# A change to a kernel

A Trainium2 kernel in raw Bass. Each change is traced through the code before it is run; then its result is given, and at the end why.

## The inputs

From the reference program:

~~~python
kernel_name = 'mk_gnn_preln_d4_gnn_r16_a83d61'
~~~

The reference program's inputs, by name, type and shape:

~~~text
x: float32 [3125, 128]
src: int32 [50000]
dst: int32 [50000]
edge_weight: float32 [50000]
L0_gnn_W0: float32 [128, 64]
L0_gnn_b0: float32 [64]
L0_gnn_W1: float32 [128, 64]
L0_gnn_b1: float32 [64]
L0_gnn_fc0: float32 [64, 1]
L0_gnn_bf0: float32 [1]
L0_gnn_fc1: float32 [64, 1]
L0_gnn_bf1: float32 [1]
L1_gnn_W_lin: float32 [128, 128]
L1_gnn_b_lin: float32 [128]
L1_gnn_W_att: float32 [256, 4]
L1_gnn_b_att: float32 [4]
L2_gnn_Wq1: float32 [128, 512]
L2_gnn_bq1: float32 [512]
L2_gnn_Wk1: float32 [128, 512]
L2_gnn_bk1: float32 [512]
L2_gnn_Wv1: float32 [128, 512]
L2_gnn_bv1: float32 [512]
L2_gnn_Ws1: float32 [128, 512]
L2_gnn_bs1: float32 [512]
L2_gnn_Wq2: float32 [512, 256]
L2_gnn_bq2: float32 [256]
L2_gnn_Wk2: float32 [512, 256]
L2_gnn_bk2: float32 [256]
L2_gnn_Wv2: float32 [512, 256]
L2_gnn_bv2: float32 [256]
L2_gnn_Ws2: float32 [512, 128]
L2_gnn_bs2: float32 [128]
L3_gnn_ln_gamma: float32 [128]
L3_gnn_ln_beta: float32 [128]
L3_gnn_W: float32 [128, 256]
L3_gnn_b: float32 [128]
~~~

## The kernel

This version passes the check below. Parts that the changes do not touch are left out, as marked.

~~~python
import concourse.bass as bass
from concourse import mybir
from contextlib import ExitStack
class Steps:
    def __init__(self, eng, sem, i, per, first=0):
        self.eng, self.sem, self.start, self.per, self.n = eng, sem, i * per + first, per, 0
    def did(self, ins):
        self.n += 1
        ins.then_inc(self.sem, 1)
    def link(self, ins):
        self.did(ins)
        self.eng.wait_ge(self.sem, self.start + self.n)
    def end(self):
        assert self.n == self.per, (self.n, self.per)
def gnn_stack(nc, a, out):
# ... lines 16 to 19 left out
    P, F = 128, 128
# ... lines 21 to 24 left out
    NP = NB * P
    J = 400
# ... lines 27 to 32 left out
    U = S4 * HU
# ... lines 34 to 38 left out
    CH = NB // CB
    CN = CB * P
    BIG = float(2.0 ** 120)
    NG = J // HU
    NS = 5
# ... lines 44 to 49 left out
    assert 0 < EP <= P and P * JM + EP * HU == E and CH * CB == NB and NG % NS == 0 and NG % 2 == 0 and G * U >= (E + NB * (P - 1)) // P
    ctx = ExitStack()
    with ctx:
# ... lines 53 to 64 left out
        t_v0 = dram("t_v0", [NP, F])
        t_v1 = dram("t_v1", [NP, 65])
        t_xl = dram("t_xl", [NP, 140])
        t_h2 = dram("t_h2", [NP, F])
        t_kv = dram("t_kv", [NP, 512])
        t_h3 = dram("t_h3", [NP, F])
# ... lines 71 to 73 left out
        acc = sb("acc", [P, NB, 512])
# ... lines 75 to 101 left out
        accf = acc[:, :, :].rearrange("p a b -> p (a b)")
        bigf = big[:, :, :].rearrange("p a b -> p (a b)")
        ring = carve(0, [U, F])
        ring140 = carve(0, [U, 140])
# ... lines 106 to 178 left out
        sc_idx = sb("sc_idx", [P, NS * HU], i32)
        sc_rec = [sb("sc_rec_s", [P, NS * HU, RW[0]]), sb("sc_rec_d", [P, NS * HU, RW[1]])]
# ... lines 181 to 212 left out
        psum_blocks = psf[:, 0:NP].rearrange("p (b f) -> p b f", f=P)
# ... lines 214 to 277 left out
        s_sc = [sem(f"scattered{k}") for k in range(NS)]
        s_cp = sem("scatter_slots_filled")
        s_scd = sem("scatter_order_done")
        s_gate = sem("gate")
        s_rec = sem("rec_back")
# ... lines 283 to 300 left out
        for stage, per in (("n0", NLN), ("n4", 2)):
# ... lines 302 to 306 left out
        def ph(name):
            if name not in made:
                made[name] = sem(name)
            return made[name]
        rounds = {n: r for r, n in enumerate(("L0h1", "L0h2", "L1C", "L2A", "L2D", "L3"))}
        rel_rounds = {n: r for r, n in enumerate(("L1", "L1C", "L2A", "L2D"))}
        EARLIER = {"L0h2": 1, "L3": 2, "L2D": 1}
        SHARED = {"L0h1": "sum", "L0h2": "sum", "L3": "sum", "L2A": "dot", "L2D": "dot"}
        HALVES = G * S4
        RING = {"L0h2": 0, "L1C": HALVES, "L2A": 2 * HALVES, "L2C": 3 * HALVES, "L2D": 4 * HALVES + XH, "L2F": 5 * HALVES + XH}
        CLOSED = {"L0h1": 1, "L0h2": 2, "L1C": 3, "L2F": 4, "L3": 5}
        KEPT = {"L0h1": 1, "L1C": 2, "L2C": 3}
        SCORED = {"L1": 1, "L2A": 2, "L2D": 3}
        BANKS = [range(b, min(b + 4, NB)) for b in range(0, NB, 4)]
        NBK = len(BANKS)
        TURNED = {"n0": 0, "n1": CH + 1, "n2": CH + NBK + 2, "n3": 2 * CH + NBK + 3, "n4": 3 * CH + NBK + 4}
        ROOTS = {"n0": 0, "statistics": CH}
        NORMED = {"n1": 0, "n2": NB, "n3": 2 * NB, "n3b": 3 * NB}
        VARS = {"n1": 0, "n2": 1, "n3": 2, "n3b": 3}
        HT = {"n0": 0, "n1": CH, "n2": CH + NBK, "n3b": 2 * CH + NBK, "n4": 3 * CH + NBK}
        MM = {"n0": 0, "n1": CH + 1, "n3": CH + NBK + 1, "n4": 2 * CH + NBK + 1}
        STORED = {"n0": 0, "n2": CH + 1, "n2b": 2 * CH + 2}
        FILLED = {"n2": 0, "n2b": CH, "n3": 2 * CH}
        ROWS = {"n0": 0, "n2": 16 * CH, "n2b": 32 * CH, "n3": 48 * CH}
        FREE = {"n2": 1, "n2b": 2, "n3": 3}
        ROOTD = float(F) ** -0.5
        SORTED = {"keys_ready": 1, "degrees": 2, "bases": 3, "ends": 4}
        SENT = [NG // NS - (h == NS - 1) for h in range(NS)]
        VALUES = [2 * SENT[g] * HU * 16 + CB * 16 for g in range(NS)]
        assert NS == CH
# ... lines 337 to 347 left out
        def copied(i, h):
            return (2 * (NG // 2) if h < 2 else 2 * G) * 16 + (i + 1) * 16
# ... lines 350 to 384 left out
        def _(sp):
# ... lines 386 to 394 left out
            def key_rows(o):
                sp.wait_ge(ph("keyT_written"), 16 * o + 16)
                with sp.Fori(0, NG // 2) as i:
                    for s in (0, 1):
                        sp.wait_ge(ph("key_rows_used"), o * NG + i * 2 + s + 1)
# ... lines 400 to 417 left out
                   (wk1, a["L2_gnn_Wk1"]), (w3, a["L3_gnn_W"]), (wq1[:, :], a["L2_gnn_Wq1"]), (wv1[:, :], a["L2_gnn_Wv1"]), (ws1[:, :], a["L2_gnn_Ws1"]),
                   (rows3[:, 0, :], a["L3_gnn_ln_gamma"].partition_broadcast(P)),
                   (rows3[:, 1, :], a["L3_gnn_ln_beta"].partition_broadcast(P)),
                   (rows3[:, 2, :], a["L3_gnn_b"].partition_broadcast(P)),
                   (rows3[:, 3, :], a["L1_gnn_b_lin"].partition_broadcast(P))]
            for h in range(4):
                wts.append((wkT[:, h, 128:129], a["L2_gnn_bk1"][h * F:(h + 1) * F].rearrange("(f a) -> f a", a=1)))
                wts.append((bq1T[:, h:h + 1], a["L2_gnn_bq1"][h * F:(h + 1) * F].rearrange("(f a) -> f a", a=1)))
                wts.append((bs1T[:, h:h + 1], a["L2_gnn_bs1"][h * F:(h + 1) * F].rearrange("(f a) -> f a", a=1)))
                for n in (h, 4 + h, 8 + h):
                    wts.append((bv4[n:n + 1, h, :], a["L2_gnn_bv1"][h * F:(h + 1) * F].rearrange("(a f) -> a f", a=1)))
            assert len(wts) == NWT
            for dst_t, w in wts:
                sp.dma_start(dst_t, w).then_inc(s_wt, 16)
            key_rows(0)
            with sp.Fori(0, CH) as i:
                sp.wait_ge(ph("n0_evac"), i + 2)
                sp.dma_start(table_rows(t_v0, i), vs).then_inc(ph("node_rows"), 16)
                sp.wait_ge(ph("node_rows"), ROWS["n0"] + i * 16 + 16)
                sp.sem_inc(ph("node_stored"), 1)
            key_rows_out(1)
            key_rows(1)
            def records_back(o):
                sp.wait_ge(s_scd, o + 1)
                sp.dma_start(rec[o][:, :, :].rearrange("p t w -> p (t w)"),
                             rec_dram[o].rearrange("(p t) w -> p (t w)", p=P)[:, 0:T * RW[o]]).then_inc(s_rec, 16)
            def rel_rows_out(o):
                sp.wait_ge(s_rele, 2 if o == 0 else 3)
                sp.dma_start(relT_dram[o].rearrange("(q r) e -> r q e", q=4), relTs[0:TQ, :, :]).then_inc(s_relw, 16)
                if o == 0:
                    sp.dma_start(dloT_dram.rearrange("(q r) e -> r q e", q=4), dloTs[0:TQ, :, :]).then_inc(s_relw, 16)
            def rel_rows(name, o):
                used = ph("rel_used")
                if name == "L1":
                    sp.sem_inc(used, 2)
                with sp.Fori(0, G) as i:
                    for h in range(S4):
                        sp.wait_ge(used, rel_rounds[name] * G * S4 + half_no(i, h) + 1)
                        rows_h = relT_dram[o][tiles_of(i, h), :].rearrange("t e -> (t e)")
                        sp.dma_start(relB[:, h % 2, :], rows_h.partition_broadcast(P)).then_inc(s_relB[h % 2], 16)
                        if name == "L1":
                            dlo_h = dloT_dram[tiles_of(i, h), :].rearrange("t e -> (t e)")
# ... lines 460 to 466 stand in the diff
            sp.wait_ge(s_relw, 32)
            rel_rows("L1", 0)
            sp.wait_ge(ph("scored"), SCORED["L1"])
            sp.dma_start(pos_dram.rearrange("(r x) f -> r (x f)", x=XR), shown[0:TQ, :, :].rearrange("p x f -> p (x f)")).then_inc(ph("pos_written"), 16)
            records_back(1)
            rel_rows_out(1)
            for g in range(NS):
                sp.wait_ge(s_sc[g], VALUES[g])
                sp.dma_start(table_rows(t_xl, g)[:, :, F:F + 12], node1[:, g * CB:(g + 1) * CB, 0:12]).then_inc(ph("xl_table"), 16)
            sp.wait_ge(s_relw, 48)
            rel_rows("L1C", 1)
            sp.wait_ge(ph("kept"), KEPT["L1C"])
            for i in range(CH):
                sp.wait_ge(ph("node_filled"), FILLED["n2"] + i + 1)
                sp.dma_start(table_rows(t_h2, i), h_all[:, i * CB:(i + 1) * CB, :]).then_inc(ph("node_rows"), 16)
                sp.wait_ge(ph("node_rows"), ROWS["n2"] + i * 16 + 16)
                sp.sem_inc(ph("node_stored"), 1)
            def rel_row_l2a(i, h):
                sp.wait_ge(ph("rel_used"), rel_rounds["L2A"] * G * S4 + half_no(i, h) + 1)
                rows_h = relT_dram[1][tiles_of(i, h), :].rearrange("t e -> (t e)")
                sp.dma_start(relB[:, h % 2, :], rows_h.partition_broadcast(P)).then_inc(s_relB[h % 2], 16)
            def rows_out(i, h):
                sp.wait_ge(s_gath[h], gathered("L2A", i))
                sp.sem_inc(s_gate, 1)
                sp.dma_start(rows_h2[:, ds((i * U + h * HU) * F, HU * F)].rearrange("p (k f) -> p k f", f=F),
                             ring[:, h * HU:(h + 1) * HU, :]).then_inc(s_rows[h], 16)
            def rows_in(i, h):
                sp.wait_ge(ph("ring_free"), RING["L2C"] + half_no(i, h) + 1)
                sp.sem_inc(s_gate, 1)
                sp.dma_start(ring[:, h * HU:(h + 1) * HU, :],
                             rows_h2[:, ds((i * U + h * HU) * F, HU * F)].rearrange("p (k f) -> p k f", f=F)).then_inc(s_rows[h], 16)
            for h in range(S4):
                rel_row_l2a(0, h)
                if h >= 2:
                    rows_out(0, h - 2)
            with sp.Fori(1, G) as i:
                for h in range(S4):
                    rel_row_l2a(i, h)
                    rows_out(*((i, h - 2) if h >= 2 else (i - 1, h + 2)))
            for h in (2, 3):
                rows_out(G - 1, h)
            for h in range(S4):
# ... lines 509 to 511 left out
            sp.wait_ge(ph("scored"), SCORED["L2A"])
# ... lines 513 to 524 left out
            for e in range(XH):
                h = e % S4
                sp.wait_ge(ph("ring_free"), RING["L2C"] + HALVES + e + 1)
                for c in (0, QU):
                    tiles = nc.values_load_multi_w_load_instructions(
                        tile_x[0:1, e * HU + c:e * HU + c + QU], engines=[mybir.EngineType.SP], min_val=0, max_val=T - 1,
                        skip_runtime_bounds_check_because="the table holds tile numbers or zero")[1]
                    for k in range(QU):
                        sp.dma_start(ring[:, h * HU + c + k, :], rows_h2[:, ds(tiles[k] * F, F)]).then_inc(s_rows[h], 16)
            for i in range(CH):
                sp.wait_ge(ph("node_filled"), FILLED["n2b"] + i + 1)
                sp.dma_start(table_rows(t_kv, i), kv[i % 2]).then_inc(ph("node_rows"), 16)
                sp.wait_ge(ph("node_rows"), ROWS["n2b"] + i * 16 + 16)
                sp.sem_inc(ph("node_stored"), 1)
            sp.wait_ge(ph("stage_free"), FREE["n2b"])
            def rel_row_l2d(i, h):
                sp.wait_ge(ph("rel_used"), rel_rounds["L2D"] * G * S4 + half_no(i, h) + 1)
                rows_h = relT_dram[1][tiles_of(i, h), :].rearrange("t e -> (t e)")
                sp.dma_start(relB[:, h % 2, :], rows_h.partition_broadcast(P)).then_inc(s_relB[h % 2], 16)
            def values_out(i, h):
                sp.wait_ge(s_gath[h], gathered("L2D", i))
# ... lines 546 to 570 left out
            for i in range(CH):
                sp.wait_ge(ph("node_filled"), FILLED["n3"] + i + 1)
                sp.dma_start(table_rows(t_h3, i), msg_all[:, i * CB:(i + 1) * CB, :]).then_inc(ph("node_rows"), 16)
# ... lines 574 to 580 left out
        def _(pool):
# ... lines 582 to 587 left out
            nc.gpsimd.iota(padb[:, JM:JE], [[1, HU]], base=T * P - EP * HU, channel_multiplier=HU, allow_small_or_imprecise_dtypes=True).then_inc(s_cst, 1)
            nc.gpsimd.memset(one_column[:, :], 1.0)
            nc.gpsimd.iota(tile_no[:, :], [[1, 4]], base=0, channel_multiplier=4, allow_small_or_imprecise_dtypes=True).then_inc(ph("tile_numbers"), 1)
            nc.gpsimd.memset(ones, 1.0).then_inc(s_cst, 1)
            pool.wait_ge(s_cst, 8)
            nc.gpsimd.affine_select(out=ident[:, :], in_=ident[:, :], compare_op=ALU.not_equal, fill=1.0,
                                    base=0, pattern=[[-1, P]], channel_multiplier=1).then_inc(s_cst, 1)
            nc.gpsimd.affine_select(out=lower, in_=lower, compare_op=ALU.is_gt, fill=0.0,
                                    base=0, pattern=[[1, P]], channel_multiplier=-1).then_inc(s_cst, 1)
            def gate(s, n):
                pool.wait_ge(s, n)
                pool.sem_inc(s_gate, 1)
            def scatter(o):
                def slots(i, h, free):
                    if free:
                        pool.wait_ge(s_sc[h], (o * SENT[h] + i) * HU * 16)
                        pool.sem_inc(s_gate, 1)
                    pool.wait_ge(ph("rows_ready"), o * NG + i * NS + h + 1)
                    pool.sem_inc(s_gate, 1)
                    j = i * NS * HU + h * HU
                    at = slice(h * HU, (h + 1) * HU)
                    nc.gpsimd.tensor_copy(sc_idx[:, at], rowI[o][:, ds(j, HU)]).then_inc(s_cp, 1)
                    nc.gpsimd.tensor_copy(sc_rec[o][:, at, :], recE[o][:, ds(j, HU), :]).then_inc(s_cp, 1)
                def send(h, ks):
                    for k in ks:
                        nc.gpsimd.indirect_dma_start(
                            rec_dram[o], bass.IndirectOffsetOnAxis(ap=sc_idx[:, h * HU + k:h * HU + k + 1], axis=0),
                            sc_rec[o][:, h * HU + k, :], None).then_inc(s_sc[h], 16)
                def group(i, h, nxt, free):
                    gate(s_cp, (o * (NG - 1) + i * NS + h) * 2 + 2)
                    send(h, range(0, QU))
                    if nxt:
                        slots(*nxt, free)
                    send(h, range(QU, HU))
                last = NG // NS - 1
                slots(0, 0, o == 1)
                for h in range(NS):
                    group(0, h, (0, h + 1) if h < NS - 1 else (1, 0), o == 1 or h == NS - 1)
                with pool.Fori(1, last) as i:
                    for h in range(NS):
                        group(i, h, (i, h + 1) if h < NS - 1 else (i + 1, 0), True)
                for h in range(NS - 1):
                    group(last, h, (last, h + 1) if h < NS - 2 else None, True)
# ... lines 631 to 637 stand in the diff
                def slots(i, h, again):
                    if again:
                        pool.wait_ge(s_gath[h], (r * G + i) * HU * 16)
                        pool.sem_inc(s_gate, 1)
                    nc.gpsimd.tensor_copy(idx_slot[:, h * HU:(h + 1) * HU],
                                          rec[o][:, tiles_of(i, h), 0].bitcast(i32)).then_inc(ph("indices"), 1)
                def fetch(h, ks):
                    for k in ks:
                        to = kv_slots(h)[:, k, :] if name == "L2D" else landing[:, h * HU + k, 0:width]
                        nc.gpsimd.indirect_dma_start(
                            to, None, table,
                            bass.IndirectOffsetOnAxis(ap=idx_slot[:, h * HU + k:h * HU + k + 1], axis=0)).then_inc(s_gath[h], 16)
                def half(i, h, nxt, again):
                    gate(ph("indices"), r * G * S4 + half_no(i, h) + 1)
                    if name in RING:
                        gate(ph("ring_free"), RING[name] + half_no(i, h) + 1)
                        if name == "L2A" and not (isinstance(i, int) and i == 0):
                            gate(s_rows[h], copied(i - 1, h))
                        if name == "L2D" and not (isinstance(i, int) and i == 0):
                            gate(s_rows[h], values_copied(i - 1, h))
                        if name == "L2D" and isinstance(i, int) and i == 0 and h >= 2:
                            gate(ph("n2b_evac"), NB + 2 + (h - 1) * HU)
                    elif not (isinstance(i, int) and i == 0):
                        gate(sig(name, "_product"), nth(name, i, h) - S4 + 3)
                    fetch(h, range(0, QU))
                    if nxt:
# ... lines 664 to 669 stand in the diff
                    for h in range(S4):
                        half(i, h, (i, h + 1) if h < S4 - 1 else (i + 1, 0), True)
                for h in range(S4):
                    half(G - 1, h, (G - 1, h + 1) if h < S4 - 1 else None, True)
# ... lines 674 to 694 stand in the diff
            gate(ph("tile_cols_kept"), 1)
            for to, c in ((picks, 0), (passed, 1)):
                for q in range(4):
                    nc.gpsimd.tensor_scalar(to[0:TQ, q, :], extra_no[0:TQ, :], tile_cols[0:TQ, c, q:q + 1], None, ALU.is_ge).then_inc(ph("extra_numbers"), 1)
            gate(ph("extra_numbers"), 9)
            nc.gpsimd.tensor_tensor(picks[0:TQ, :, :], picks[0:TQ, :, :], passed[0:TQ, :, :], ALU.subtract).then_inc(ph("picks_made"), 1)
            gate(ph("sm_carried"), 4)
            gate(ph("extras_known"), 1)
            for at, end in ((0, 1028), (1540, 2052), (2564, 3076)):
                nc.gpsimd.memset(accf[:, at:end], 0.0)
            nc.gpsimd.memset(accf[:, 7172:NB * 512], 0.0).then_inc(ph("L2C_zeroed"), 1)
            for h in range(3):
                gate(ph("sm_returned"), h + 1)
# ... lines 708 to 717 stand in the diff
            flow = Steps(dve, ph("flow"), 0, 0)
            link = flow.link
            def bc(v, n):
                return v.unsqueeze(len(v.shape)).to_broadcast(list(v.shape) + [n])
            link(V.memset(kI, NP))
            link(V.memset(oI, NP))
            link(V.memset(wF, 0.0))
            link(V.memset(fill[0], 0.0))
            link(V.memset(fill[1], 0.0))
            V.memset(bv4[:, :, :], 0.0)
            V.memset(fill[0].rearrange("p (t w) -> p t w", w=RW[0])[:, :, 1], -1.0)
            V.memset(fill[1].rearrange("p (t w) -> p t w", w=RW[1])[:, :, 1], -1.0).then_inc(s_pad, 1)
            V.memset(x[:, NFULL, :], 0.0).then_inc(s_xz, 1)
            link(V.memset(zero_s[:, :], 0.0))
            dve.wait_ge(s_cst, 10)
            link(V.tensor_scalar(flag0, pidx[:, 0:1], float(EP), None, ALU.is_ge))
            link(V.tensor_scalar(padb[:, JM:JE], padb[:, JM:JE], flag0[:, 0:1], None, ALU.mult))
            link(V.memset(padb[:, 0:JM], 0.0))
            link(V.memset(padb[:, JE:J], 0.0))
            dve.sem_inc(ph("key_rows_used"), 2)
            def keys(o):
                key = kI if o == 0 else oI
                link(V.tensor_single_scalar(tI, key, P - 1, ALU.bitwise_and))
                link(V.tensor_copy(loF[o], tI))
                dve.sem_inc(ph("sort_steps"), 1)
                link(V.tensor_single_scalar(tI, key, 7, ALU.arith_shift_right))
                link(V.tensor_copy(hiF[o], tI))
            def records_of_edges(o):
                other = oI if o == 0 else kI
                link(V.tensor_copy(recE[o][:, :, 1], loF[o]))
                link(V.tensor_copy(recE[o][:, :, 0].bitcast(i32), other))
                if o == 0:
                    link(V.tensor_copy(recE[0][:, :, 2], wF))
            def high_one_hots(o, i, s):
                return V.tensor_tensor(ohhi[:, s, :].rearrange("p (k b) -> p k b", b=NB),
                                       bc(hiF[o][:, ds(i * 2 * HU + s * HU, HU)], NB),
                                       bval[:, 0:NB].unsqueeze(1).to_broadcast([P, HU, NB]), ALU.is_equal)
            def count_tiles(o):
                with dve.Fori(0, NG // 2) as i:
                    for s in (0, 1):
                        dve.wait_ge(ph("counted"), o * NG + i * 2 + s + 1)
                        V.tensor_tensor(ohlo[:, s * HU:(s + 1) * HU, :], bc(loF[o][:, ds(i * 2 * HU + s * HU, HU)], P),
# ... lines 760 to 776 left out
                dve.wait_ge(ph("counts_kept"), (o + 1) * NG + 2)
# ... lines 778 to 788 left out
            def rows_of_edges(o):
                def low(i, s):
                    g = o * NG + i * 2 + s
                    dve.wait_ge(s_rowsB[s], (o * (NG // 2) + i + 1) * 16)
                    dve.wait_ge(ph("found"), g + 1)
                    V.tensor_scalar(ohTl[:, s, :], loB[:, s, :], pidx[:, 0:1], None, ALU.is_equal).then_inc(ph("key_rows_used"), 1)
                def high(i, s):
                    g = o * NG + i * 2 + s
# ... lines 797 to 800 left out
                def mask(i, s):
                    g = o * NG + i * 2 + s
# ... lines 803 to 805 left out
                def then(i, s):
                    g = o * NG + i * 2 + s
# ... lines 808 to 821 left out
                    V.scalar_tensor_tensor(rowI[o][:, ds(i * 2 * HU + s * HU, HU)], low_, float(TP), high_, ALU.mult, ALU.add).then_inc(ph("rows_ready"), 1)
                last = NG // 2 - 1
# ... lines 824 to 857 left out
                    m = nth(name, i, h)
                    s = h % 2
                    dve.wait_ge(sig(name, "_product"), m + 1)
                    if weighted:
                        V.tensor_copy(relw[:, s, :, 0:2], rec[o][:, tiles_of(i, h), 1:3]).then_inc(sig(name, "_weights"), 1)
                        dve.wait_ge(sig(name, "_weights"), m + 1)
                        for k in range(HU):
                            last = V.tensor_scalar(oh[:, s * HU + k, :], iota_p, relw[:, s, k, 0:1], relw[:, s, k, 1:2],
                                                   ALU.is_equal, ALU.mult)
                        last.then_inc(sig(name, "_onehot"), 1)
                    else:
                        one_hots(oh[:, s * HU:(s + 1) * HU, :], o, i, h, iota_p).then_inc(sig(name, "_onehot"), 1)
                each_half(dve, half)
            def records(o):
                dve.wait_ge(s_rec, 16 * (o + 1))
                V.tensor_copy(blk[o][:, :], mapI[o]).then_inc(s_relf, 1)
                V.tensor_copy(relF, rec[o][:, :, 1]).then_inc(s_relf, 1)
                dve.wait_ge(s_relf, o * 2 + 2)
                dve.sem_inc(ph("rel_ready"), 1)
            dve.wait_ge(ph("sources_loaded"), 32)
            keys(0)
            count_tiles(0)
            rows_of_edges(0)
            dve.wait_ge(s_x, 32)
            dve.sem_inc(ph("node_turned"), 1)
            with dve.Fori(0, CH) as i:
                s = Steps(dve, ph("node_dve"), i, NLN, DONE["n0"])
                dve.wait_ge(ph("node_turned"), TURNED["n0"] + i + 1)
                layer_norm(s, x[:, ds(i * CB, CB), :], lambda: dve.wait_ge(ph("node_root"), ROOTS["n0"] + i + 1))
                s.link(V.tensor_scalar(hs, hs, 0.0, None, ALU.max))
                s.end()
            keys(1)
            count_tiles(1)
            rows_of_edges(1)
            records(0)
            link(V.tensor_single_scalar(dI, rec[0][:, :, 0].bitcast(i32), P - 1, ALU.bitwise_and))
            link(V.tensor_copy(dloF, dI))
            dve.sem_inc(ph("dlo_ready"), 1)
            link(V.tensor_single_scalar(dI, rec[0][:, :, 0].bitcast(i32), 7, ALU.arith_shift_right))
            link(V.tensor_copy(dhiF, dI))
            dve.wait_ge(ph("node_rows"), ROWS["n0"] + 16 * CH)
            dve.wait_ge(s_rele, 2)
            link(V.tensor_copy(iota_p, iota_f[:, :]))
# ... lines 901 to 908 stand in the diff
                y, q = acc[:, :, 200:264], acc[:, :, 264:328]
                link(V.tensor_scalar(m, dg, 0.0, None, ALU.is_gt))
                link(V.tensor_tensor(t, dg, m, ALU.mult))
                link(V.tensor_scalar(r, m, -1.0, 1.0, ALU.mult, ALU.add))
                link(V.tensor_tensor(t, t, r, ALU.add))
                link(V.reciprocal(r, t))
                link(V.tensor_tensor(r, r, m, ALU.mult))
                link(V.tensor_tensor(y, agg, bc(r, 64), ALU.mult))
                link(V.tensor_tensor(y, y, brow[:, 0:1, hop * 64:hop * 64 + 64].to_broadcast([P, NB, 64]), ALU.add))
                link(V.tensor_tensor(q, y, brow[:, 1:2, hop * 64:hop * 64 + 64].to_broadcast([P, NB, 64]), ALU.mult))
                link(V.tensor_reduce(z, q, AX, ALU.add))
                dve.sem_inc(ph("l0e_sum"), 1)
                dve.wait_ge(ph("l0e_gate"), hop + 1)
                link(V.scalar_tensor_tensor(q, y, 0.0, bc(g, 64), ALU.min, ALU.mult))
                link(V.scalar_tensor_tensor(q, y, 0.0, q, ALU.max, ALU.add))
                xp = x[:, :, hop * 64:hop * 64 + 64]
                link(V.tensor_tensor(xp, xp, q, ALU.add))
            dve.wait_ge(s_w0, 128)
            encode(0, acc[:, :, 0:64], acc[:, :, 128])
            sweep_one_hots("L0h2", 0, True)
            dve.wait_ge(ph("closed"), CLOSED["L0h2"])
            encode(1, psum_blocks[:, :, 0:64], psum_blocks[:, :, 64])
            def statistics(stage, wait=None):
                for b in range(NB):
                    if wait is not None:
                        dve.wait_ge(ph("node_normed"), wait + b + 1)
                    flow.did(V.bn_stats(bst[:, b, :], (x if wait is None else h_all)[:, b, :]))
                dve.wait_ge(ph("flow"), flow.start + flow.n)
                for b in range(NB):
                    flow.did(V.bn_aggr(mean_var[:, b, :], bst[:, b, :]))
                dve.wait_ge(ph("flow"), flow.start + flow.n)
                link(V.tensor_scalar(dev, mean_var[:, :, 1], 1e-5, None, ALU.add))
                dve.sem_inc(ph("node_stats"), 1)
                dve.wait_ge(ph("node_root"), ROOTS["statistics"] + VARS[stage] + 1)
                link(V.reciprocal(inv, dev))
                link(V.scalar_tensor_tensor(shift, mean_var[:, :, 0], -1.0, inv, ALU.mult, ALU.mult))
                dve.sem_inc(ph("node_stats"), 1)
            dve.wait_ge(s_wt, NWT * 16)
            for n in range(3):
                link(V.tensor_reduce(third[:, n:n + 1], ident[0:12, 4 * n:4 * n + 4], AX, ALU.add))
            bv_all, bv_now, bv_out = bv4[:, :, :].rearrange("p h f -> p (h f)"), bv_part[0:12, :], bv12[:, :, :].rearrange("p h f -> p (h f)")
            for n in range(3):
                link(V.tensor_copy(bv_now, bv_all))
# ... lines 952 to 962 left out
            for n, bank in enumerate(BANKS):
                part = slice(bank[0], bank[-1] + 1)
                dve.wait_ge(ph("node_mm"), MM["n1"] + n + 1)
                link(V.tensor_tensor(xl[:, part, :], psum_blocks[:, part, :], rows3[:, 3:4, :].to_broadcast([P, len(bank), F]), ALU.add))
# ... lines 967 to 976 left out
            for table, values in ((node12, node1[:, :, 12:16]), (node11, node1[:, :, 0:4])):
                link(V.tensor_copy(rest, values))
                split(link, [table[:, :, c, :] for c in range(3)], rest)
# ... lines 980 to 1134 left out
            def messages_first(i, h):
                s = h % 2
                dve.wait_ge(ph("L1C_looked"), half_no(i, h) + 1)
                rel_one_hots("L1C", i, h, ohTb[:, s, :]).then_inc(ph("rel_used"), 1)
                dve.wait_ge(ph("L1C_product"), half_no(i, h) + 1)
                one_hots(oh[:, s * HU:(s + 1) * HU, :], 1, i, h).then_inc(ph("L1C_onehot"), 1)
            def messages(i, h):
                s = Steps(dve, ph("L1C_dve"), i, 5 * S4)
                s.n = 5 * h
                pl = looked_up("L1C", i, h)
                dve.wait_ge(s_gath[h], gathered("L1C", i))
                z = zE[:, h % 2, :, :]
                g = ring140[:, h * HU:(h + 1) * HU, :]
# ... lines 1148 to 1156 left out
            dve.wait_ge(ph("xl_table"), 16 + 16 * NS)
# ... lines 1158 to 1161 left out
            dve.wait_ge(ph("closed"), CLOSED["L1C"])
            link(V.tensor_tensor(x[:, :, :], x[:, :, :], psum_blocks, ALU.add))
            dve.sem_inc(ph("kept"), 1)
# ... lines 1165 to 1173 left out
            statistics("n2")
# ... lines 1175 to 1180 left out
            def scores_l2a(i, h, nxt):
# ... lines 1182 to 1184 left out
                def total(k):
                    dve.wait_ge(sig("L2A", "_multiplied"), m * HU + k + 5)
                    V.tensor_reduce(aS[:, s * HU + k, 0:2], prod[:, k % 4, 0:2 * P].rearrange("p (h c) -> p h c", h=2), AX,
                                    ALU.add).then_inc(sig("L2A", "_reduced"), 1)
                dve.wait_ge(s_gath[h], gathered("L2A", i))
                for k in range(HU):
                    dve.wait_ge(sig("L2A", "_q"), m * HU + k + 1)
                    q = ps[:, k % 4, :].rearrange("p (h c) -> p h c", h=4)
                    g = ring[:, h * HU + k, :].unsqueeze(1).to_broadcast([P, 4, F])
                    dve.wait_ge(ph("L2A_summed"), m * HU + k + 1)
                    dve.wait_ge(sig("L2A", "_reduced"), m * HU + k + 1)
                    V.tensor_tensor(prod[:, k % 4, :].rearrange("p (h c) -> p h c", h=4), q, g, ALU.mult).then_inc(sig("L2A", "_multiplied"), 1)
# ... lines 1197 to 1202 left out
                pl = looked_up("L2A", i, h)
                dve.wait_ge(ph("L2A_summed"), m * HU + HU + 4)
                dve.wait_ge(sig("L2A", "_reduced"), m * HU + HU + 4)
                V.tensor_tensor(alpha[:, tiles_of(i, h), :], aS[:, sl, :], pl, ALU.add).then_inc(sig("L2A", "_scored"), 1)
            def one_hots_l2a(i, h):
                s = h % 2
                dve.wait_ge(sig("L2A", "_looked"), half_no(i, h) + 1)
                rel_one_hots("L2A", i, h, ohTq[:, s, :])
                rel_one_hots("L2A", i, h, ohT[:, s, :]).then_inc(ph("rel_used"), 1)
# ... lines 1212 to 1218 left out
            dve.wait_ge(ph("node_stored"), STORED["n2"] + CH + 1)
# ... lines 1220 to 1223 left out
            dve.wait_ge(sig("L2A", "_scored"), G * S4 + 2)
# ... lines 1225 to 1239 left out
            def values_l2c(now, nxt):
                m, s, _, _, table, first = now
                windows = [w for c in (0, QU) for w in nc.values_load_multi_w_load_instructions(
                    table[0:1, ds(first + c, QU)], engines=[mybir.EngineType.DVE], min_val=0, max_val=(NB - 1) * 4 * PER + PER - 1,
# ... lines 1244 to 1270 left out
            dve.sem_inc(ph("kept"), 1)
# ... lines 1272 to 1274 left out
            for i in range(CH):
                for b in range(CB):
                    n = i * CB + b
                    dve.wait_ge(ph("n2b_mm"), n + 1)
                    if b == 0 and i >= 2:
                        dve.wait_ge(ph("node_stored"), STORED["n2b"] + i)
# ... lines 1281 to 1285 left out
            dve.wait_ge(ph("node_stored"), STORED["n2b"] + CH)
# ... lines 1287 to 1292 left out
            def one_hots_l2d(i, h):
                dve.wait_ge(sig("L2D", "_looked"), nth("L2D", i, h) + 1)
                rel_one_hots("L2D", i, h, ohT[:, h % 2, :]).then_inc(ph("rel_used"), 1)
            def scores_l2d(i, h, nxt):
                s = h % 2
                m = nth("L2D", i, h)
                sl = slice(s * HU, (s + 1) * HU)
                def total(k):
                    dve.wait_ge(sig("L2D", "_multiplied"), m * HU + k + 5)
                    V.tensor_reduce(aS[:, s * HU + k, 0:2], ps[:, k % 4, 0:2 * P].rearrange("p (h c) -> p h c", h=2), AX,
                                    ALU.add).then_inc(sig("L2D", "_reduced"), 1)
                dve.wait_ge(s_gath[h], gathered("L2D", i))
                for k in range(HU):
                    dve.wait_ge(sig("L2D", "_q"), m * HU + k + 1)
                    q = ps[:, k % 4, 0:2 * P]
                    V.tensor_tensor(q, q, kv_slots(h)[:, k, 0:256], ALU.mult).then_inc(sig("L2D", "_multiplied"), 1)
# ... lines 1309 to 1314 left out
                dve.wait_ge(sig("L2D", "_reduced"), m * HU + HU + 4)
                V.tensor_copy(alpha[:, tiles_of(i, h), 0:2], aS[:, sl, 0:2]).then_inc(sig("L2D", "_scored"), 1)
# ... lines 1317 to 1328 left out
            dve.wait_ge(sig("L2D", "_scored"), 2 * G * S4 + 2)
# ... lines 1330 to 1352 left out
            link(V.tensor_tensor(x[:, :, :], x[:, :, :], psum_blocks, ALU.add))
            dve.sem_inc(ph("node_turned"), 1)
            dve.sem_inc(ph("node_stored"), 1)
            statistics("n3")
            statistics("n3b", NORMED["n3"])
# ... lines 1358 to 1366 left out
            for i in range(CH):
                part = slice(i * CB, (i + 1) * CB)
                dve.wait_ge(ph("node_mm"), MM["n3"] + i + 1)
# ... lines 1370 to 1376 left out
            sweep_one_hots("L3", 1, False)
            dve.wait_ge(ph("closed"), CLOSED["L3"])
            dve.sem_inc(ph("node_turned"), 1)
            for i in range(CH):
                part = slice(i * CB, (i + 1) * CB)
                V.tensor_tensor(acc[:, part, 0:F], psum_blocks[:, part, :], bc(sums[:, part, 3], F), ALU.mult).then_inc(ph("node_dve"), 1)
# ... lines 1383 to 1388 left out
        def _(act):
            A = nc.scalar
            act.sem_inc(ph("counts_kept"), 2)
            def keep_counts(o):
                act.wait_ge(ph("keyT_turned"), o + 1)
                A.activation(loTs[0:JQ, :, :].rearrange("p q e -> p (q e)"), ps[0:JQ, 7, :], ACT.Copy).then_inc(ph("keyT_copied"), 1)
                with act.Fori(0, NG // 2) as i:
                    for s in (0, 1):
                        act.wait_ge(ph("counted"), o * NG + i * 2 + s + 3)
                        A.activation(counts[:, :, ds(i * 2 * HU + s * HU, HU)],
                                     ps[:, 4 + s, 0:HU * NB].rearrange("p (k b) -> p b k", b=NB), ACT.Copy).then_inc(ph("counts_kept"), 1)
            def high_bases(o):
                act.wait_ge(ph("sort_steps"), SORTED["bases"] + o * 4)
                with act.Fori(0, NG // 2) as i:
                    for s in (0, 1):
                        act.wait_ge(ph("found"), o * NG + i * 2 + s + 1)
# ... lines 1405 to 1410 left out
            with act.Fori(0, CH) as i:
                act.wait_ge(ph("node_dve"), DONE["n0"] + i * NLN + VAR)
                A.activation(st[:, 32:32 + CB], st[:, 24:24 + CB], ACT.Sqrt).then_inc(ph("node_root"), 1)
                act.wait_ge(ph("node_turned"), TURNED["n0"] + i + 2)
                act.wait_ge(ph("node_mm"), MM["n0"] + i + 1)
                A.activation(hT, psf[:, 0:CN], ACT.Copy).then_inc(ph("node_hT"), 1)
                act.wait_ge(ph("node_mm"), MM["n0"] + i + 2)
                act.wait_ge(ph("node_stored"), STORED["n0"] + i + 1)
# ... lines 1419 to 1491 left out
            def keep_h2(i):
                act.wait_ge(ph("node_normed"), NORMED["n2"] + (i + 1) * CB)
                act.sem_inc(ph("node_filled"), 1)
                act.wait_ge(ph("node_turned"), TURNED["n2"] + i + 2)
                A.activation(h2T[:, i * CN:(i + 1) * CN], psf[:, 0:CN], ACT.Copy).then_inc(ph("node_hT"), 1)
            root("n2")
            norm("n2", 0, h_all, ACT.Relu, x)
            for i in range(CH):
                if i + 1 < CH:
                    norm("n2", i + 1, h_all, ACT.Relu, x)
                keep_h2(i)
            def sum_heads(i, h):
                s = h % 2
                m = half_no(i, h)
                act.wait_ge(sig("L2A", "_scored"), m + 1)
                for k in range(HU):
                    act.wait_ge(sig("L2A", "_multiplied"), m * HU + k + 5)
# ... lines 1509 to 1513 left out
            act.sem_inc(sig("L2A", "_scored"), 2)
# ... lines 1515 to 1519 left out
            act.wait_ge(ph("kept"), KEPT["L2C"])
            keep_flags(0)
            for i in range(CH):
                for h in range(4):
                    act.wait_ge(ph("n2b_o"), i * 4 + h + 1)
                    at = 2048 - 1024 * (h % 2)
                    A.activation(acc[:, i * CB:(i + 1) * CB, h * P:(h + 1) * P], psf[:, at:at + CN].rearrange("p (b f) -> p b f", f=P),
# ... lines 1527 to 1543 left out
            root("n3")
            for i in range(CH):
                norm("n3", i, h_all, ACT.Relu, x)
# ... lines 1547 to 1549 left out
            for i in range(CH):
                act.wait_ge(ph("node_turned"), TURNED["n3"] + i + 2)
# ... lines 1552 to 1556 left out
        def _(pe):
            M = nc.tensor
            def count(o):
# ... lines 1560 to 1564 left out
                with pe.Fori(0, NG // 2) as i:
                    for s in (0, 1):
                        pe.wait_ge(ph("tile_keys"), o * NG + i * 2 + s + 1)
                        pe.wait_ge(ph("counts_kept"), o * NG + i * 2 + s + 1)
# ... lines 1569 to 1578 left out
            def find(o):
                def compare(i, s):
                    g = o * NG + i * 2 + s
# ... lines 1582 to 1588 left out
                def add_up(i, s):
                    g = o * NG + i * 2 + s
# ... lines 1591 to 1600 left out
                end = NG // 2 - 1
# ... lines 1602 to 1617 left out
            def sweep_sums(name, o, width, degrees=False):
# ... lines 1619 to 1621 left out
                def half(i, h):
# ... lines 1623 to 1625 left out
                    for k in range(HU):
# ... lines 1627 to 1630 left out
                        ins = M.matmul(psum_blocks[:, ds(b, 1), 0:width], oh[:, s, :], ring[:, h * HU + k, 0:width].unsqueeze(1),
# ... lines 1632 to 1647 left out
            with pe.Fori(0, CH) as i:
                pe.wait_ge(ph("node_dve"), DONE["n0"] + i * NLN + NLN)
# ... lines 1650 to 1652 left out
                pe.wait_ge(ph("node_hT"), HT["n0"] + i + 1)
# ... lines 1654 to 1672 left out
            sweep_sums("L0h1", 0, F, True)
            pe.wait_ge(ph("kept"), KEPT["L0h1"])
            sweep_sums("L0h2", 0, 65)
# ... lines 1676 to 1704 left out
            for bank in BANKS:
                pe.wait_ge(ph("node_normed"), NORMED["n1"] + bank[-1] + 1)
                for b in bank:
                    last = M.transpose(psum_blocks[:, b, :], h_all[:, b, :], ident[:, :])
                last.then_inc(ph("node_turned"), 1)
            for n, bank in enumerate(BANKS):
                pe.wait_ge(ph("node_hT"), HT["n1"] + n + 1)
                for b in bank:
                    nodes = hT_all[:, b * P:(b + 1) * P]
                    M.matmul(ps[:, 7, b * 8:(b + 1) * 8], nodes, watt[:, :], start=True, stop=True)
                    last = M.matmul(psum_blocks[:, b, :], nodes, wlin[:, :], start=True, stop=True)
# ... lines 1716 to 1783 left out
            def look_up(name, i, h, blocks, one_hots):
                pe.wait_ge(ph("rel_used"), rel_rounds[name] * G * S4 + half_no(i, h) + 3)
                pe.wait_ge(ph(name + "_read"), half_no(i, h) + 1)
                table = node12[:, :, :, :].rearrange("p b c f -> p b (c f)")
                for k in range(HU):
                    last = M.matmul(ps[:, 7, k * 12:(k + 1) * 12].unsqueeze(1), one_hots[:, h % 2, k * P:(k + 1) * P],
                                    table[:, ds(blocks[k], 1), :], start=True, stop=True)
# ... lines 1791 to 1797 left out
            for what in ("_product", "_looked"):
                pe.sem_inc(ph("L1C" + what), 2)
            pe.sem_inc(ph("L1C_read"), 1)
            open_sums(7, True)
            def look_c(i, h):
                look_up("L1C", i, h, blocks_of(1, i, h), ohTb)
            def sums_c(i, h):
# ... lines 1805 to 1808 left out
                for k in range(HU):
                    last = M.matmul(psum_blocks[:, ds(blocks[k], 1), :], oh[:, (h % 2) * HU + k, :],
                                    ring140[:, h * HU + k, 0:F].unsqueeze(1), start=False, stop=False)
# ... lines 1812 to 1816 left out
            pe.wait_ge(ph("kept"), KEPT["L1C"])
# ... lines 1818 to 1824 left out
            turn_h("n2", 0, h_all)
            for i in range(CH):
                pe.wait_ge(ph("node_hT"), HT["n2"] + i + 1)
                if i + 1 < CH:
                    turn_h("n2", i + 1, h_all)
# ... lines 1830 to 1835 left out
            pe.wait_ge(ph("stage_free"), FREE["n2"])
            pe.sem_inc(ph("L2A_read"), 1)
            pe.sem_inc(sig("L2A", "_looked"), 2)
            pe.sem_inc(ph("L2A_summed"), 4)
            pe.sem_inc(sig("L2A", "_multiplied"), 4)
            pe.sem_inc(sig("L2A", "_reduced"), 4)
            def queries_l2a(i, h):
# ... lines 1843 to 1845 left out
                pe.wait_ge(ph("rel_used"), rel_rounds["L2A"] * G * S4 + m + 3)
                for k in range(HU):
                    pe.wait_ge(sig("L2A", "_multiplied"), m * HU + k + 1)
                    M.matmul(ps[:, k % 4, :].unsqueeze(1), ohT[:, s, k * P:(k + 1) * P], big[:, ds(blocks[k], 1), :],
                             start=True, stop=True).then_inc(sig("L2A", "_q"), 1)
                look_up("L2A", i, h, blocks, ohTq)
# ... lines 1852 to 1855 left out
            def values_l2c(m, h, loaded):
                pe.wait_ge(s_rows[h], loaded)
                pe.wait_ge(ph("L2C_onehot"), m + 1)
                for k in range(HU):
                    if k % QU == 0:
                        pe.wait_ge(ph("L2C_added"), m * HU + k + QU)
                    M.matmul(ps[:, k, 0:4 * WN], ring[:, h * HU + k, :], ohw[:, h % 2, k * P:(k + 1) * P],
# ... lines 1863 to 1870 left out
            def by_heads(n, to, weights):
                for h in range(4):
                    last = M.matmul(to, acc[:, n, h * P:(h + 1) * P], weights(h), start=h == 0, stop=h == 3)
                return last
            pe.wait_ge(ph("n2b_ready"), 1)
            pe.wait_ge(ph("kept"), KEPT["L2C"])
# ... lines 1877 to 1879 left out
            for i in range(CH):
                pe.wait_ge(ph("n2b_flT"), i + 1)
                for h in range(4):
                    if h > 1:
                        pe.wait_ge(ph("n2b_h1"), i * 4 + h - 1)
                    by_nodes(2048 - 1024 * (h % 2),
                             [(wv1[:, h * P:(h + 1) * P],
                               lambda c, w: acc[:, i * CB + c // P:i * CB + (c + w) // P, h * P:(h + 1) * P]),
# ... lines 1888 to 1901 left out
            def queries_l2d(i, h):
                s = h % 2
                m = nth("L2D", i, h)
                blocks = blocks_of(1, i, h)
                pe.wait_ge(ph("rel_used"), rel_rounds["L2D"] * G * S4 + half_no(i, h) + 3)
                for k in range(HU):
                    pe.wait_ge(sig("L2D", "_reduced"), m * HU + k + 1)
                    last = M.matmul(ps[:, k % 4, 0:256].unsqueeze(1), ohT[:, s, k * P:(k + 1) * P], q2[:, ds(blocks[k], 1), :],
                                    start=True, stop=True)
                    last.then_inc(sig("L2D", "_q"), 1)
                pe.wait_ge(sig("L2D", "_q"), m * HU + HU)
                pe.sem_inc(sig("L2D", "_looked"), 1)
# ... lines 1914 to 1924 left out
            def sums_f(i, h):
# ... lines 1926 to 1929 left out
                for k in range(HU):
                    last = M.matmul(psum_blocks[:, ds(blocks[k], 1), :], ohv[:, (h % 2) * HU + k, :],
# ... lines 1932 to 1945 left out
            sweep_sums("L3", 1, F)
            def turn_sums(i):
# ... lines 1948 to 1950 left out
                for b in range(CB):
                    at = 2048 * (i % 2) + b * P
                    last = M.transpose(psf[:, at:at + P], acc[:, i * CB + b, 0:F], ident[:, :])
# ... lines 1954 to 1983 left out
~~~

## The check

Each version is built for the chip and then run in the instruction-level simulator with its race detector on. The run must end, and the outputs must be finite and agree with the reference within bounds. A version can fail by a data race, a semaphore race, a deadlock, NaN or inf, wrong values, a read of memory that it has not written, or a refusal by the build. The simulator fills memory that was never written with NaN and refuses most reads of bytes that still belong to an earlier tile.

## Change 1, to the kernel above

~~~diff
--- before.py
+++ after.py
@@ -460,7 +460,7 @@
                             sp.dma_start(dloB[:, h % 2, :], dlo_h.partition_broadcast(P)).then_inc(s_dloB[h % 2], 16)
             records_back(0)
             rel_rows_out(0)
-            sp.wait_ge(ph("kept"), KEPT["L0h1"])
+            sp.wait_ge(ph("v1_ready"), 1)
             sp.dma_start(t_v1.rearrange("(b p) f -> p b f", p=P), acc[:, :, 64:129]).then_inc(ph("v1_table"), 16)
             sp.wait_ge(ph("n1_done"), 1)
             sp.dma_start(t_xl.rearrange("(b p) f -> p b f", p=P)[:, :, 0:F], xl).then_inc(ph("xl_table"), 16)
@@ -631,7 +631,7 @@
                 for h in range(NS):
                     gate(s_sc[h], (o + 1) * SENT[h] * HU * 16)
                 pool.sem_inc(s_scd, 1)
-            def gathers(name, o, table, width, landing):
+            def gathers(name, o, table, width, landing, *ready):
                 r = rounds[name]
                 if name in RING and RING[name] == 0:
                     pool.sem_inc(ph("ring_free"), S4)
@@ -664,6 +664,8 @@
                         slots(*nxt, again)
                     fetch(h, range(QU, HU))
                 slots(0, 0, r > 0)
+                for stored, n in ready:
+                    gate(stored, n)
                 for h in range(S4):
                     half(0, h, (0, h + 1) if h < S4 - 1 else (1, 0), r > 0 or h == S4 - 1)
                 with pool.Fori(1, G - 1) as i:
@@ -674,21 +676,17 @@
             gate(s_filled, 32)
             scatter(0)
             gate(s_rec, 16)
-            gate(ph("node_rows"), ROWS["n0"] + 16 * CH)
-            gate(ph("rows_ready"), 2 * NG)
-            gathers("L0h1", 0, t_v0, 128, ring)
-            gate(ph("v1_table"), 16)
-            gathers("L0h2", 0, t_v1, 65, ring)
+            gathers("L0h1", 0, t_v0, 128, ring, (ph("node_rows"), ROWS["n0"] + 16 * CH), (ph("rows_ready"), 2 * NG))
+            gathers("L0h2", 0, t_v1, 65, ring, (ph("v1_table"), 16))
             scatter(1)
             gate(ph("pos_written"), 16)
             for b in range(NB):
                 nc.gpsimd.indirect_dma_start(
                     node1[:, b, 4:12], None, pos_dram,
                     bass.IndirectOffsetOnAxis(ap=node_pos[:, b:b + 1], axis=0)).then_inc(s_sc[b // CB], 16)
-            gate(ph("xl_table"), 16 + 16 * NS)
-            gathers("L1C", 1, t_xl, 140, ring140)
-            gate(ph("node_rows"), ROWS["n2"] + 16 * CH)
-            gathers("L2A", 1, t_h2, F, ring)
+            gate(s_rec, 32)
+            gathers("L1C", 1, t_xl, 140, ring140, (ph("xl_table"), 16 + 16 * NS))
+            gathers("L2A", 1, t_h2, F, ring, (ph("node_rows"), ROWS["n2"] + 16 * CH))
             gate(ph("sm_turned"), 5)
             nc.gpsimd.iota(extra_no, [[1, NX]], base=0, channel_multiplier=0, allow_small_or_imprecise_dtypes=True).then_inc(ph("extra_numbers"), 1)
             gate(ph("extra_numbers"), 1)
@@ -708,10 +706,8 @@
                 nc.gpsimd.memset(tot[:, h, :], 0.0)
                 nc.gpsimd.memset(pw[:, h, :], 0.0).then_inc(ph("L2C_zeroed"), 1)
             gate(ph("sm_back"), 4)
-            gate(ph("node_rows"), ROWS["n2b"] + 16 * CH)
-            gathers("L2D", 1, t_kv, 512, None)
-            gate(ph("node_rows"), ROWS["n3"] + 16 * CH)
-            gathers("L3", 1, t_h3, F, ring)
+            gathers("L2D", 1, t_kv, 512, None, (ph("node_rows"), ROWS["n2b"] + 16 * CH))
+            gathers("L3", 1, t_h3, F, ring, (ph("node_rows"), ROWS["n3"] + 16 * CH))
         @block.vector
         def _(dve):
             V = nc.vector
@@ -901,8 +897,10 @@
             V.memset(zero_b, 0.0).then_inc(ph("sums_zero"), 1)
             sweep_one_hots("L0h1", 0, True)
             dve.wait_ge(ph("closed"), CLOSED["L0h1"])
-            link(V.tensor_copy(acc[:, :, 0:F], psum_blocks))
+            link(V.tensor_copy(acc[:, :, 64:F], psum_blocks[:, :, 64:F]))
             link(V.tensor_copy(acc[:, :, 128], weights_sum))
+            dve.sem_inc(ph("v1_ready"), 1)
+            link(V.tensor_copy(acc[:, :, 0:64], psum_blocks[:, :, 0:64]))
             dve.sem_inc(ph("kept"), 1)
             def encode(hop, agg, dg):
                 m, t, r, z, g = (l0_small[:, n, 0:NB] for n in range(5))
~~~

### Trace

1. The hunks in order.
 - SP: the store of `acc[:, :, 64:129]` to `t_v1` waits on new semaphore `v1_ready` >= 1 instead of `kept` >= 1.
 - `gathers` gains `*ready`.
 - Its gates now run after `slots(0, 0, r > 0)` and before the first `half`. This touches `idx_slot[:, 0:HU]`, `indices`, `s_gath[0]` and, for L0h2, `ring_free`.
 - Pool call sites: the outer gates for L0h1, L0h2, L1C, L2A, L2D and L3 become arguments, and `gate(s_rec, 32)` is added before L1C.
 - DVE: the single copy of `psum_blocks` into `acc[:, :, 0:F]` becomes two copies, columns 64:128 and then 0:64. The degree column 128 and `sem_inc(v1_ready, 1)` come between them.

2. Does the `t_v1` store see every byte it reads? It reads columns 64 to 128 inclusive. `link(V.tensor_copy(acc[:, :, 64:F], psum_blocks[:, :, 64:F]))` writes 64..127 and `link(V.tensor_copy(acc[:, :, 128], weights_sum))` writes 128. `link` attaches a completion increment on `flow` and then waits for it, so both writes are finished when DVE issues `sem_inc(ph("v1_ready"), 1)`. All 65 columns are covered.

3. What may write `acc` while that DMA is in flight? The second copy writes columns 0..63 and `encode(0, ...)` writes 200:264 and 264:328. None overlaps 64..128 inside any 512-wide block. The encode writes interleave with the store by block exactly as the 0:64 copy does, so a byte-level comparison separates them. Column 128 is only read by `encode` as `dg`. `encode` also reads `acc[:, :, 0:64]`, which the third linked copy finishes first. The small encode arrays come from `l0_small`, whose placement is left out, and their timing against the store differs only by the DMA starting earlier.

4. Can PE start L0h2 over PSUM that the last copy still reads? PE does `pe.wait_ge(ph("kept"), KEPT["L0h1"])` before `sweep_sums("L0h2", 0, 65)`. `kept` rises only after the linked copy of columns 0:64. The printed PE code therefore cannot meet DVE in those banks. The operands are DVE reads of PSUM into SBUF, 64 columns per block; the Trainium skill's PSUM page allows DVE to read PSUM, and each copy has one PSUM input. The split is legal.

5. Semaphore counts on this path. `v1_ready` has one increment of 1 and one wait for 1. `kept` still gets its increments in the same order, and SP's next printed use is `KEPT["L1C"]` = 2. `flow` gains one step, but its target is tracked in `flow.n` as the code is built, and no printed wait on another engine names it. One more semaphore is allocated; the total is not printed, so it cannot be held against the limit.

6. L0h1 on Pool. The order is `gate(s_rec, 16)`, then `slots(0, 0, False)`, then gates on `node_rows` and `rows_ready` >= 2*NG, then `half(0, 0, ...)`. The early copy reads column 0 of `rec[0]`, which `records_back(0)` fills with +16 on `s_rec`, so those bytes exist. It may now run while DVE is still in the last trips of `rows_of_edges(1)`. Could `ring` be touched early over sort scratch? No: `fetch` is called only inside `half`, after both gates. Could `idx_slot` share bytes with sort scratch? Its allocation is among the left-out lines, so that stays unread here. No printed line gives it an alias.

7. L0h2, r = 1. `slots(0, 0, True)` waits `s_gath[0]` >= G*HU*16. The L0h1 DMAs on h = 0 are G trips of HU, each 16, so that value is the exact full total and every earlier reader of `idx_slot[:, 0:HU]` is complete. The next increment of `s_gath[0]` comes from a fetch issued after this wait, so nothing can fill the count early. The DMA page's full-count rule is satisfied. `rec[0]` is still valid. The gate on `v1_table` >= 16 then precedes the first read of `t_v1`.

8. `ring_free` in L0h2. `pool.sem_inc(ph("ring_free"), S4)` now runs before the `v1_table` gate instead of after it. Does that release ring slots too soon? The first `half` waits `ring_free` >= 1, but it is entered only after `v1_table`. `v1_table` follows the SP store, `v1_ready`, and DVE's wait on `closed` for L0h1, so PE has finished reading the ring by then. SP's wait on `ring_free` uses `RING["L2C"]` offsets, at least 3*HALVES, far from these four. The early credit is harmless on the printed lines.

9. L1C, r = 2. The first copy reads `rec[1]`, for which the `xl_table` gate formerly stood in front. SP issues `records_back(1)` after `pos_written`, and `s_rec` reaches 32 only from both loads. SP's `wait_ge(s_scd, 2)` is met by the end of `scatter(1)`, and the first load was already consumed by `gate(s_rec, 16)`. So 32 means both have landed. Is there a cycle? Pool waits `pos_written`, issues the `node1` fetches, then waits `s_rec`; SP issues the record load before it waits for those fetches in `VALUES`. No cycle arises. The wait on `s_gath[0]` is 2*G*HU*16, again the whole sum. `t_xl` is read only after `xl_table` >= 16 + 16*NS.

10. L2A, r = 3. The index copy waits 3*G*HU*16 and reads the same `rec[1]`. The `t_h2` gate precedes `fetch(0, range(0, QU))`. Middle trips use `slots(*nxt, again)` inside `half` as before, with waits at (3*G + i)*HU*16. The last trip passes None after h = S4 - 1, so no extra `indices` increment appears. Per round `indices` still rises by G*S4, matching `r * G * S4 + half_no(i, h) + 1`.

11. L2D, r = 4, and L3, r = 5. The waits are 4*G and 5*G times HU*16, all from issued DMAs. L2C's extra row copies use `s_rows`, not `s_gath`. For L2D, Pool has passed `sm_back` before the early copy; the gate on `node_rows` still precedes any write to `kv_slots`. For L3 the first halves have no ring gate, so they rely on `node_rows` at `ROWS["n3"] + 16 * CH`, which is still ahead of `half(0, 0)`. `rec[1]` is needed by L3, and DVE's L3 work reads it without any printed write.

12. Pool neighbours. Its index copy raises `indices`, and `gate(ph("indices"), ...)` precedes the DMA that reads the slot, so the page's warning about Q7 cores and consecutive Pool instructions is met by that completion wait. The `ready` gates sit between the copy and that wait and weaken neither. `s_gate` gains one increment, and no printed line waits on it.

13. Weighing. Every table read keeps its gate before the first fetch, and the new early read of `rec[1]` has its own. The riskiest new accesses are the early `idx_slot` write during the sort tail, whose storage is unseen, and the `t_v1` store beside the 0:64 copy, closed by the linked copies before `v1_ready` and disjoint columns. The forecast is that the version should pass, with the unseen placement of `idx_slot` as the main remaining doubt.

Verdict before the run: it passes the check (chance of passing: 87 in 100).

### Result

The version passed the check. It also gave the right result on a Trainium2 chip.

## Why change 1 passed

A near version failed with a data race:

~~~text
RaceCondition: Single-core race (core 0)
READ(rec_d) without proper synchronization with prior op WRITE(rec_d) that updates rec_back to 32, but this READ only waited on rec_back >= 16. The prior op is SDMA packets on HWDGE queue of SP (qSPDynamicHW) engines 0,1,2,3,4,5,6,7,8,9,10,11,12,13,14,15 (#273 on engine 0).
Prior Instruction I-264 :  SP DMACopy wait:S[scatter_order_done]>=2 out=[dt.float32@rec_d_set:[[832, 128], [1, 832]]] in=[dt.float32@rec_by_dst_set:[[852, 128], [1, 832]]] queue=qSPDynamicHW mode=Copy oob_is_err=True cce_op=AluOpType.bypass single_packet=False ant_dge_precooked=True  update:S[rec_back]+=16
[cut]
~~~

From that version to this one:

~~~diff
--- before.py
+++ after.py
@@ -685,4 +685,5 @@
                     node1[:, b, 4:12], None, pos_dram,
                     bass.IndirectOffsetOnAxis(ap=node_pos[:, b:b + 1], axis=0)).then_inc(s_sc[b // CB], 16)
+            gate(s_rec, 32)
             gathers("L1C", 1, t_xl, 140, ring140, (ph("xl_table"), 16 + 16 * NS))
             gathers("L2A", 1, t_h2, F, ring, (ph("node_rows"), ROWS["n2"] + 16 * CH))
~~~

The change moves the first index copy of each `gathers` call ahead of the gates passed as `*ready`. The weakest place is L1C. `slots(0, 0, r > 0)` reads `rec[1]` through `rec[o][:, tiles_of(i, h), 0]`, and the `xl_table` gate now comes after that read. `gate(s_rec, 32)`, placed before the call, keeps it right. `records_back(0)` and `records_back(1)` each add 16 to `s_rec`, and `gate(s_rec, 16)` has already seen the first load land. So 32 needs the second load's full increment.

The near version differs only by lacking that line. Its message names a READ of `rec_d` that "only waited on rec_back >= 16" after the SP write I-264, which raises `rec_back` to 32. The printed part of the message does not name the reading instruction; it is likely this Pool copy.

In the kernel before the change `gate(ph("xl_table"), 16 + 16 * NS)` stood before the copy. SP issues the last `NS` stores that it counts only after `rel_rows_out(1)` waits for `s_rele` 3. That count likely depends on DVE's `dve.wait_ge(s_rec, 16 * (o + 1))`; the linking lines are left out.

The deciding rule is the Trainium skill's DMA page: data has landed only at the full semaphore count, and a dependent access must wait for it. The message confirms the missing wait.

The trace in hindsight. The forecast was right. Step 9 decided it: it found that the `xl_table` gate used to precede the `rec[1]` read, that 32 needs both loads, and that the new gate makes no cycle. The closing step ranked `idx_slot` and another access above this one, although the near version's run shows the `rec[1]` read was the one that breaks. Steps 3, 5 and 6 left placement or a semaphore total to unprinted lines. The build and the simulator pass settle those doubts for the checker, and one correct chip run is consistent with them.

To carry over. When a prefetch copy is hoisted above a gate on the table it indexes, check whether that gate also, through other engines, covered the DMA that fills the copy's own source, and find a direct full-count wait for that source.
